# A change to a kernel

A Trainium2 kernel in Tile. Each change is traced through the code before it is run; then its result is given, and at the end why.

## The inputs

From the reference program:

~~~python
kernel_name = 'mk_decoder_preln_d1_seqx_r4_6cbac6'
~~~

The reference program's inputs, by name, type and shape:

~~~text
x: float32 [4, 512, 256]
ctx_1024: float32 [4, 1601, 256]
mask_BxSxS2_bk1: bool [4, 512, 1601]
L0_attn_W_in: float32 [1024, 256]
L0_attn_W_conv: float32 [512, 1, 4]
L0_attn_b_conv: float32 [512]
L0_attn_W_x: float32 [32, 512]
L0_attn_W_dt: float32 [512, 512]
L0_attn_b_dt: float32 [512]
L0_attn_W_out: float32 [256, 512]
L0_attn_A_log: float32 [512, 16]
L0_attn_D: float32 [512]
L0_xattn_Wq: float32 [256, 256]
L0_xattn_bq: float32 [256]
L0_xattn_Wk: float32 [256, 256]
L0_xattn_bk: float32 [256]
L0_xattn_Wv: float32 [256, 256]
L0_xattn_bv: float32 [256]
L0_xattn_Wo: float32 [256, 256]
L0_xattn_bo: float32 [256]
L0_ffn_Wg: float32 [8, 256]
L0_ffn_W1: float32 [8, 704, 256]
L0_ffn_W2: float32 [8, 704, 256]
L0_ffn_W3: float32 [8, 256, 704]
~~~

## The kernel

This version passes the check below. Parts that the changes do not touch are left out, as marked.

~~~python
from contextlib import ExitStack
import concourse.bass as bass
import concourse.tile as tile
from concourse import mybir
from concourse.bass import IndirectOffsetOnAxis
F32 = mybir.dt.float32
FPR = mybir.dt.float32r
BF = mybir.dt.bfloat16
U8 = mybir.dt.uint8
I32 = mybir.dt.int32
U32 = mybir.dt.uint32
AF = mybir.ActivationFunctionType
ALU = mybir.AluOpType
AX = mybir.AxisListType
PSUM = bass.MemoryType.PSUM
DRAM = bass.MemoryType.DRAM
MULT, ADD, SUB, MAX, MIN = ALU.mult, ALU.add, ALU.subtract, ALU.max, ALU.min
NB, S, D, DI, NS = 4, 512, 256, 512, 16
CK, WIN = 1601, 512
NE, H = 8, 704
T = NB * S
CAP, NTL = 640, 5
XGR = 2048
ROW = D + 2
# ... lines 25 to 27 left out
def body(tc, x, ctx, mask, small, bo, winT, wdtT, wxB, woutT, wqT, wkT, wv, woT, wgT, w12, w3, out):
    nc = tc.nc
    V, G, A, P, SP = nc.vector, nc.gpsimd, nc.scalar, nc.tensor, nc.sync
    main = ExitStack()
    dp = main.enter_context(tc.tile_pool(name="dram", bufs=1, space=DRAM))
    x2d = dp.tile([T, D], F32, name="x2d")
    xg = dp.tile([NE * XGR, ROW], F32, name="xg")
# ... lines 35 to 38 left out
    sb = phF.enter_context(tc.tile_pool(name="sb", bufs=1, side="right"))
    ss = phS.enter_context(tc.tile_pool(name="ss", bufs=1, side="left"))
    psm = phF.enter_context(tc.tile_pool(name="psm", bufs=3, space=PSUM))
    pst = phF.enter_context(tc.tile_pool(name="pst", bufs=2, space=PSUM))
    psb = phS.enter_context(tc.tile_pool(name="psb", bufs=3, space=PSUM))
    def wt(shape, name, pool=ss):
        return pool.tile(shape, F32, tag=name, name=name)
    A.preload_act_table_set("natural_log_exp_and_others")
    xt, xf = {}, {}
    def load_x(b, to, name):
# ... lines 49 to 64 stand in the diff
    SP.dma_start(w_q, wqT)
    w_k = ct([128, 2, D], F32, "w_k")
    SP.dma_start(w_k, wkT)
    w_g = ct([128, 2, NE], F32, "w_g")
    SP.dma_start(w_g, wgT)
    ident = ct([128, 128], F32, "ident")
    G.memset(ident, 1.0)
    G.affine_select(ident, ident, [[-1, 128]], ALU.is_equal, 0.0, base=0, channel_multiplier=1)
    half = ct([128, 4], F32, "half")
    G.memset(half, -0.5)
    negA = ct([128, 4, NS], F32, "negA")
    A.activation(negA.rearrange("p a b -> p (a b)"), sm[:, C_ALOG:C_ALOG + 64], AF.Exp)
    V.tensor_scalar(negA.rearrange("p a b -> p (a b)"), negA.rearrange("p a b -> p (a b)"), -1.0, None, MULT)
    flags = ct([128, 24], F32, "flags")
    G.memset(flags, 0.0)
    ones_bf = ct([128, 128], BF, "ones_bf")
    G.memset(ones_bf, 1.0)
    tri_bf = ct([128, 128], BF, "tri_bf")
    G.affine_select(tri_bf, ones_bf, [[1, 128]], ALU.is_gt, 0.0, base=0, channel_multiplier=-1)
    negi_bf = ct([128, 128], BF, "negi_bf")
    G.memset(negi_bf, NEG)
    G.affine_select(negi_bf, negi_bf, [[-1, 128]], ALU.is_equal, 0.0, base=0, channel_multiplier=1)
    iota8 = ct([128, 8], F32, "iota8")
    G.iota(iota8, [[1, 8]], base=0, channel_multiplier=0, allow_small_or_imprecise_dtypes=True)
    base8 = ct([128, 8], F32, "base8")
    G.iota(base8, [[XGR, 8]], base=0, channel_multiplier=0, allow_small_or_imprecise_dtypes=True)
    tokid = ct([128, 16], I32, "tokid")
    G.iota(tokid, [[128, 16]], base=0, channel_multiplier=1)
    kc1 = ct([128, 13], F32, "kc1")
    G.iota(kc1, [[-128, 13]], base=2048, channel_multiplier=-1, allow_small_or_imprecise_dtypes=True)
    kc2 = ct([128, 13], F32, "kc2")
    G.iota(kc2, [[128, 13]], base=1, channel_multiplier=1, allow_small_or_imprecise_dtypes=True)
    macc = ct([128, NE], BF, "macc")
    G.memset(macc, 0.0)
    wvo = ct([128, 2, D], F32, "wvo")
    bob = ct([128, D], F32, "bob")
    def cp(eng, o, i):
        if eng == "a":
            A.activation(o, i, AF.Identity)
        elif eng == "v":
            V.tensor_copy(o, i)
        else:
            G.tensor_copy(o, i)
    def mm_ps(name):
# ... lines 109 to 115 stand in the diff
    for e in range(NE):
        SP.dma_start(xg[e * XGR:e * XGR + CAP, :].rearrange("(j p) d -> p j d", p=128), fill)
    SP.dma_start(out[T:T + CAP, :].rearrange("(j p) d -> p j d", p=128), fill[:, :, 0:D])
    wvt = sb.tile([128, 2, D], F32, tag="fx", bufs=4, name="wvt")
    SP.dma_start(wvt, wv)
    wot = sb.tile([128, 2, D], F32, tag="fx", bufs=4, name="wot")
    SP.dma_start(wot, woT)
    bor = sb.tile([1, D], F32, tag="bor", name="bor")
    SP.dma_start(bor, bo)
    onesr = sb.tile([1, 128], F32, tag="onesr", name="onesr")
    G.memset(onesr, 1.0)
    def prep_w():
        ps = mm_ps("ps_wvo")
# ... lines 129 to 134 left out
        for c in range(2):
            V.tensor_copy(bvb[:, c, :], sm[:, C_BV + c:C_BV + c + 1].to_broadcast([128, 128]))
        ps = mm_ps("ps_bo")
# ... lines 138 to 141 left out
    def rstd_of(var, n):
        t = sb.tile([128, n], F32, tag=f"rs{n}", bufs=3, name="rs")
        V.tensor_scalar(t, var, EPS, None, ADD)
        r = sb.tile([128, n], F32, tag=f"rr{n}", bufs=3, name="rr")
        G.tensor_tensor(r, t, half[:, 0:n], ALU.pow)
# ... lines 147 to 151 left out
    def ln(dst, src):
# ... lines 153 to 155 left out
        V.tensor_scalar(dst, src, mv[:, 0:1], r, SUB, MULT)
    st8 = {}
    def a_steps(b):
        d = st8.setdefault(b, {})
        xn = {}
        def s_ln(tt):
            def f():
                xn[tt] = sb.tile([128, D], F32, tag="xn", bufs=4, name=f"xn{b}_{tt}")
                ln(xn[tt], xt[b][:, tt, :])
            return f
        def s_tp():
            d["xnT"] = sb.tile([128, 2, S], F32, tag="fx", bufs=4, name=f"xnT{b}")
            for c in range(2):
                ps = tp_ps(f"ps_xnT{b}{c}")
                for tt in range(4):
                    P.transpose(ps[:, tt * 128:(tt + 1) * 128], xn[tt][:, c * 128:(c + 1) * 128], ident)
                cp("a" if c else "v", d["xnT"][:, c, :], ps)
        def s_in(j):
            def f():
# ... lines 175 to 183 stand in the diff
                    o = d["xs"][:, j, :]
                    w = C_WCONV + 4 * j
                    A.activation(o, ps, AF.Identity, bias=sm[:, C_BCONV + j:C_BCONV + j + 1], scale=sm[:, w + 3:w + 4])
                    for s in range(1, 4):
                        V.scalar_tensor_tensor(o[:, s:], ps[:, 0:S - s], sm[:, w + 3 - s:w + 4 - s], o[:, s:], MULT, ADD)
            return f
        def s_silu():
            for k in ("xs", "sr"):
                f = d[k].rearrange("p a b -> p (a b)")
                A.activation(f, f, AF.Silu)
        def s_B():
            d["B"] = ss.tile([128, 4, NS], F32, tag="B", bufs=2, name=f"B{b}")
            ps = tp_ps(f"ps_B{b}")
            for tt in range(4):
                for k in range(4):
                    P.matmul(ps[:, tt * NS:(tt + 1) * NS], d["xs"][:, k, tt * 128:(tt + 1) * 128], w_xB[:, k, :],
                             start=k == 0, stop=k == 3)
            cp("v", d["B"].rearrange("p a b -> p (a b)"), ps[:, 0:64])
        def s_dt(h):
            def f():
                if h == 0:
                    d["dt"] = ss.tile([128, 4, S], F32, tag="dt", bufs=2, name=f"dt{b}")
# ... lines 206 to 214 stand in the diff
            def f():
                z = d["zb"].rearrange("p a b -> p (a b)")
                t = d["dt"][:, 2 * h:2 * h + 2, :].rearrange("p a b -> p (a b)")
                xs = d["xs"][:, 2 * h:2 * h + 2, :].rearrange("p a b -> p (a b)")
                G.tensor_scalar(t, z, 40.0, -1e30, MIN, MAX)
                A.activation(t, t, AF.Exp)
                A.activation(t, t, AF.Ln, bias=1.0)
                V.tensor_tensor(t, t, z, MAX)
                V.tensor_tensor(z, t, xs, MULT)
            return f
        def s_uT(h):
            def f():
                if h == 0:
                    d["uT"] = ss.tile([128, 4, DI], F32, tag="uT", bufs=2, name=f"uT{b}")
                for q in range(2):
                    ps = tp_ps(f"ps_uT{b}{h}{q}")
                    for i in range(2):
                        for j in range(2):
                            tt = 2 * q + i
                            P.transpose(ps[:, (2 * i + j) * 128:(2 * i + j + 1) * 128], d["zb"][:, j, tt * 128:(tt + 1) * 128], ident)
                    cp("a" if q else "v", d["uT"][:, 2 * q:2 * q + 2, h * 256:(h + 1) * 256], ps.rearrange("p (a b) -> p a b", a=2))
            return f
        return [s_ln(t) for t in range(4)] + [s_tp] + [s_in(j) for j in range(8)] + [s_silu, s_B] + [
# ... lines 238 to 246 stand in the diff
        for tt in range(4):
            t = ss.tile([128, DI], F32, tag="bt", bufs=5, name=f"bt{b}_{n}_{tt}")
            eng = BENG[cnt[0] % len(BENG)]
            cnt[0] += 1
            sc = d["B"][:, tt, n:n + 1]
            if eng == "a":
                A.activation(t, d["uT"][:, tt, :], AF.Copy, scale=sc)
            elif eng == "g":
                G.tensor_scalar(t, d["uT"][:, tt, :], sc, 1.0, MULT, MULT)
            else:
                V.tensor_scalar(t, d["uT"][:, tt, :], sc, None, MULT)
            bt.append(t)
        for j in range(4):
            ps = psb.tile([128, 512], F32, tag="b", name=f"ps_b{b}_{n}_{j}")
            for tt in range(4):
                P.transpose(ps[:, tt * 128:(tt + 1) * 128], bt[tt][:, j * 128:(j + 1) * 128], ident)
            V.tensor_tensor_scan(a[:, j, :], a[:, j, :], ps, 0.0, MULT, ADD)
        if n == 0:
            d["S"] = ss.tile([128, 4, S], F32, tag="S", bufs=2, name=f"S{b}")
# ... lines 266 to 317 stand in the diff
                ps = tp_ps(f"ps_cxT{b}{c}")
                for kc in range(4):
                    P.transpose(ps[:, kc * 128:(kc + 1) * 128], d["cx"][:, kc, c * 128:(c + 1) * 128], ident)
                cp("a" if c else "v", d["cxT"][:, c, :], ps)
        def s_K(j):
            def f():
                if j == 0:
                    d["KT"] = sb.tile([128, 2, WIN], F32, tag="KT", name=f"KT{b}")
                ps = mm_ps(f"ps_K{b}{j}")
                for c in range(2):
                    P.matmul(ps, w_k[:, c, j * 128:(j + 1) * 128], d["cxT"][:, c, :], start=c == 0, stop=c == 1)
                A.activation(d["KT"][:, j, :], ps, AF.Identity, bias=sm[:, C_BK + j:C_BK + j + 1])
            return f
        def s_V(h):
            def f():
                if h == 0:
                    d["VT"] = sb.tile([128, 4, D], F32, tag="VT", name=f"VT{b}")
                ps = mm_ps(f"ps_V{b}{h}")
                for i in range(2):
                    kc = 2 * h + i
                    for c in range(2):
                        P.matmul(ps[:, i * D:(i + 1) * D], d["cxT"][:, c, kc * 128:(kc + 1) * 128], wvo[:, c, :],
                                 start=c == 0, stop=c == 1)
# ... lines 341 to 353 stand in the diff
            def f():
                if tt == 0:
                    d["mv2"] = sb.tile([128, 4, 2], F32, tag="mv2", name=f"mv2{b}")
                ps = mm_ps(f"ps_out{b}{tt}")
                for j in range(4):
                    P.matmul(ps[:, 0:D], d["S"][:, j, tt * 128:(tt + 1) * 128], w_out[:, j, :], start=j == 0, stop=j == 3)
                x2 = xf[b][:, tt, :]
                V.tensor_tensor(x2, ps[:, 0:D], x2, ADD)
                r0 = b * S + tt * 128
                SP.dma_start(x2d[r0:r0 + 128, :], x2)
                stats(d["mv2"][:, tt, :], x2)
            return f
        def s_ln2():
            r = rstd_of(d["mv2"][:, :, 1], 4)
            for tt in range(4):
                d[f"x2n{tt}"] = sb.tile([128, D], F32, tag="xn", bufs=4, name=f"x2n{b}{tt}")
                V.tensor_scalar(d[f"x2n{tt}"], xf[b][:, tt, :], d["mv2"][:, tt, 0:1], r[:, tt:tt + 1], SUB, MULT)
        def s_tp():
            d["x2T"] = sb.tile([128, 2, S], F32, tag="fx", bufs=4, name=f"x2T{b}")
            for c in range(2):
                ps = tp_ps(f"ps_x2T{b}{c}")
                for tt in range(4):
                    P.transpose(ps[:, tt * 128:(tt + 1) * 128], d[f"x2n{tt}"][:, c * 128:(c + 1) * 128], ident)
                cp("a" if c else "v", d["x2T"][:, c, :], ps)
        def s_Q(j):
            def f():
                if j == 0:
                    d["QT"] = sb.tile([128, 2, S], F32, tag="fx", bufs=4, name=f"QT{b}")
                ps = mm_ps(f"ps_Q{b}{j}")
                for c in range(2):
                    P.matmul(ps, w_q[:, c, j * 128:(j + 1) * 128], d["x2T"][:, c, :], start=c == 0, stop=c == 1)
                A.activation(d["QT"][:, j, :], ps, AF.Identity, bias=sm[:, C_BQ + j:C_BQ + j + 1])
            return f
        def s_att(qt):
            def f():
                ps = mm_ps(f"ps_s{b}{qt}")
                for c in range(2):
                    P.matmul(ps, d["QT"][:, c, qt * 128:(qt + 1) * 128], d["KT"][:, c, :], start=c == 0, stop=False)
                P.matmul(ps, negi_bf, d["mw"][:, qt, :], start=False, stop=True)
                nm = sb.tile([128, 3], F32, tag="nm", bufs=3, name=f"nm{b}{qt}")
                V.tensor_reduce(nm[:, 0:1], ps, AX.X, MAX, negate=True)
                V.tensor_scalar(flags[:, 4 + 4 * b + qt:5 + 4 * b + qt], nm[:, 0:1], 5e8, None, ALU.is_gt)
                p = sb.tile([128, WIN], F32, tag="p", bufs=2, name=f"p{b}{qt}")
                A.activation(p, ps, AF.Exp, bias=nm[:, 0:1], accum_out=nm[:, 1:2])
                V.reciprocal(nm[:, 2:3], nm[:, 1:2])
                pp = tp_ps(f"ps_p{b}{qt}")
                for kc in range(4):
                    P.transpose(pp[:, kc * 128:(kc + 1) * 128], p[:, kc * 128:(kc + 1) * 128], ident)
                pT = sb.tile([128, WIN], F32, tag="pT", bufs=2, name=f"pT{b}{qt}")
                cp("a", pT, pp)
                po = mm_ps(f"ps_o{b}{qt}")
                for kc in range(4):
                    P.matmul(po[:, 0:D], pT[:, kc * 128:(kc + 1) * 128], d["VT"][:, kc, :], start=kc == 0, stop=kc == 3)
                x3 = sb.tile([128, D], F32, tag="x3", bufs=2, name=f"x3{b}{qt}")
                V.scalar_tensor_tensor(x3, po[:, 0:D], nm[:, 2:3], xf[b][:, qt, :], MULT, ADD)
                r0 = b * S + qt * 128
                SP.dma_start(out[r0:r0 + 128, :], x3)
                d[f"x3{qt}"] = x3
                if qt % 2 == 0:
                    d["mv3"] = sb.tile([128, 2, 2], F32, tag="mv3", bufs=2, name=f"mv3{b}{qt}")
                stats(d["mv3"][:, qt % 2, :], x3)
            return f
        def s_rows(g):
            def f():
                r = rstd_of(d["mv3"][:, :, 1], 2)
                rows = sb.tile([128, 2, 2, ROW], F32, tag="rows", bufs=2, name=f"rows{b}{g}")
                d["rows"] = rows
                pg = tp_ps(f"ps_g{b}{g}")
                for i in range(2):
                    qt = 2 * g + i
                    V.tensor_scalar(rows[:, i, :, 0:D], d[f"x3{qt}"].unsqueeze(1).to_broadcast([128, 2, D]),
                                    d["mv3"][:, i, 0:1], r[:, i:i + 1], SUB, MULT)
                    pt = tp_ps(f"ps_x3T{b}{qt}")
                    for c in range(2):
                        P.transpose(pt[:, c * 128:(c + 1) * 128], rows[:, i, 0, c * 128:(c + 1) * 128], ident)
                    xT = sb.tile([128, 2, 128], F32, tag="xT", bufs=2, name=f"xT{b}{qt}")
                    cp("a", xT.rearrange("p a b -> p (a b)"), pt[:, 0:256])
                    for c in range(2):
                        P.matmul(pg[:, i * NE:(i + 1) * NE], xT[:, c, :], w_g[:, c, :], start=c == 0, stop=c == 1)
                sc = sb.tile([128, 2, NE], F32, tag="sc", bufs=2, name=f"sc{b}{g}")
                V.tensor_copy(sc.rearrange("p a b -> p (a b)"), pg[:, 0:2 * NE])
                d["sc"] = sc
            return f
        def s_route(g):
            def f():
# ... lines 439 to 447 left out
                V.tensor_tensor(oh, iota8.unsqueeze(1).to_broadcast([128, 4, NE]),
                                ixf.rearrange("p a b -> p (a b)").unsqueeze(2).to_broadcast([128, 4, NE]), ALU.is_equal)
                oh4 = oh.rearrange("p (a b) e -> p a b e", a=2)
                m = sb.tile([128, 2, NE], BF, tag="m", bufs=2, name=f"m{b}{g}")
                V.tensor_tensor(m, oh4[:, :, 0, :], oh4[:, :, 1, :], ADD)
                pr = tp_ps(f"ps_r{b}{g}")
                for i in range(2):
                    o = pr[:, i * NE:(i + 1) * NE]
                    P.matmul(o, tri_bf, m[:, i, :], start=True, stop=False)
                    P.matmul(o, ones_bf, macc, start=False, stop=i == 0)
                    if i:
                        P.matmul(o, ones_bf, m[:, 0, :], start=False, stop=True)
                for i in range(2):
                    V.tensor_tensor(macc, macc, m[:, i, :], ADD)
                rk = sb.tile([128, 2, NE], F32, tag="rk", bufs=2, name=f"rk{b}{g}")
                V.tensor_tensor(rk, pr[:, 0:2 * NE].rearrange("p (a e) -> p a e", a=2),
                                base8.unsqueeze(1).to_broadcast([128, 2, NE]), ADD)
                V.tensor_tensor(oh4, oh4, rk.unsqueeze(2).to_broadcast([128, 2, 2, NE]), MULT)
                sl = sb.tile([128, 4], F32, tag="sl", bufs=2, name=f"sl{b}{g}")
                V.tensor_reduce(sl, oh, AX.X, ADD)
# ... lines 468 to 471 left out
                V.tensor_copy(rows[:, :, :, D + 1].bitcast(I32), tokid[:, t0:t0 + 2].unsqueeze(2).to_broadcast([128, 2, 2]))
                for i in range(2):
                    for k in range(2):
                        n = 2 * i + k
                        ins = G.indirect_dma_start(xg[:, :], IndirectOffsetOnAxis(ap=si[:, n:n + 1], axis=0), rows[:, i, k, :], None)
                        tc.declare_no_dep(ins.ins, group="xg", reason="the rows differ")
                        tc.add_to_no_dep_group("xg", ins.ins)
            return f
        L += [s_y(j) for j in range(4)] + [s_out(t) for t in range(4)] + [s_ln2, s_tp, s_Q(0), s_Q(1)]
        for g in range(2):
            L += [s_att(2 * g), s_att(2 * g + 1), s_rows(g), s_route(g)]
        return L
# ... lines 484 to 493 stand in the diff
            F = f_steps(b - 1)
            for f in F[0:4]:
                f()
            lists.append((F[4:], 0.0, 14.0))
        if b + 1 < NB:
            lists.append((a_steps(b + 1), 0.5, 13.5))
        lists.append((k_steps(b), 2.0, 15.0))
        side = sorted(((t0 + (t1 - t0) * i / len(L), k, i, f) for k, (L, t0, t1) in enumerate(lists) for i, f in enumerate(L)),
                      key=lambda v: v[:3])
        for n in range(NS):
            s_n(b, n)
            while side and side[0][0] <= n:
                side.pop(0)[3]()
        for v in side:
            v[3]()
    load_x(NB - 1, xf, "xf")
    F = f_steps(NB - 1)
    for f in F[0:8]:
# ... lines 512 to 514 left out
    mw = mo.enter_context(tc.tile_pool(name="mw", bufs=1, side="left"))
    for f in F[8:]:
        f()
    ps = tp_ps("ps_tot")
    P.matmul(ps[:, 0:NE], ones_bf, macc, start=True, stop=True)
    tot = sb.tile([128, NE], F32, tag="tot", name="tot")
    V.tensor_scalar(tot, ps[:, 0:NE], CAP + 0.5, None, ALU.is_gt)
    V.tensor_reduce(flags[:, 20:21], tot, AX.X, MAX)
    fm = sb.tile([128, 1], F32, tag="fm", name="fm")
    V.tensor_reduce(fm, flags, AX.X, MAX)
    ps = tp_ps("ps_fl")
    P.transpose(ps[0:1, 0:128], fm, ident)
    bad_f = ct([1, 1], F32, "bad_f")
    V.tensor_reduce(bad_f, ps[0:1, 0:128], AX.X, MAX)
    bad_i = ct([1, 1], I32, "bad_i")
    V.tensor_copy(bad_i, bad_f)
    HT = CAP // 2
    def split(hi, lo, src):
        A.activation(hi, src, AF.Copy)
        V.tensor_tensor(lo, src, hi.bitcast(F32), SUB)
    def load_w(e):
        wa = mw.tile([128, 2, 2 * H], F32, tag="wa", bufs=2, name=f"wa{e}")
        for c in range(2):
            SP.dma_start(wa[:, c, :], w12[e, :, c, :])
        wb = mw.tile([128, 6, D], F32, tag="wb", bufs=2, name=f"wb{e}")
        SP.dma_start(wb, w3[e])
        return wa, wb
    def load_x_rows(e):
        xr = mx_.tile([128, NTL, ROW], F32, tag="xr", bufs=2, name=f"xr{e}")
        SP.dma_start(xr, xg[e * XGR:e * XGR + CAP, :].rearrange("(j p) d -> p j d", p=128))
        return xr
    ld, lx, pr = {}, {}, {}
    def prep_steps(e):
        d = pr[e] = {}
        def s_wa(c, h):
            def f():
                if c == 0 and h == 0:
                    d["wah"] = mw.tile([128, 2, 2 * H], FPR, tag="wah", bufs=2, name=f"wah{e}")
                    d["wal"] = mw.tile([128, 2, 2 * H], FPR, tag="wal", bufs=2, name=f"wal{e}")
                cs = slice(h * 768, min(2 * H, h * 768 + 768))
                split(d["wah"][:, c, cs], d["wal"][:, c, cs], ld[e][0][:, c, cs])
            return f
        def s_wb(h):
            def f():
                if h == 0:
                    d["wbh"] = mw.tile([128, 6, D], FPR, tag="wbh", bufs=2, name=f"wbh{e}")
                    d["wbl"] = mw.tile([128, 6, D], FPR, tag="wbl", bufs=2, name=f"wbl{e}")
                hs = slice(h * 3, h * 3 + 3)
                split(d["wbh"][:, hs, :], d["wbl"][:, hs, :], ld[e][1][:, hs, :])
            return f
        def s_x(j):
            def f():
                if j == 0:
                    d["xh"] = mx_.tile([128, 2, CAP], FPR, tag="xh", bufs=2, name=f"xh{e}")
                    d["xl"] = mx_.tile([128, 2, CAP], FPR, tag="xl", bufs=2, name=f"xl{e}")
                xr = lx[e]
                ps = py.tile([128, 512], F32, tag="y", name=f"ps_xe{e}{j}")
                for c in range(2):
                    P.transpose(ps[:, c * 128:(c + 1) * 128], xr[:, j, c * 128:(c + 1) * 128], ident)
                pv = ps[:, 0:256].rearrange("p (a b) -> p a b", a=2)
                cs = slice(j * 128, (j + 1) * 128)
                A.activation(d["xh"][:, :, cs], pv, AF.Copy)
                V.tensor_tensor(d["xl"][:, :, cs], pv, d["xh"][:, :, cs].bitcast(F32), SUB)
            return f
        W = [s_wa(0, 0), s_wa(1, 0), s_wa(0, 1), s_wa(1, 1), s_wb(0), s_wb(1)]
        X = [s_x(j) for j in range(NTL)]
        return W, X
# ... lines 582 to 590 left out
    def expert_steps(e):
        L = []
        d = pr[e]
        def s_h(hc):
            def f():
                if hc == 0:
                    d["gh"] = mx_.tile([128, 6, CAP], FPR, tag="gh", bufs=1, name=f"gh{e}")
                    d["gl"] = mx_.tile([128, 6, CAP], FPR, tag="gl", bufs=1, name=f"gl{e}")
                gh, gl = d["gh"], d["gl"]
                pg_ = pg.tile([128, 2, 512], F32, tag="g", name=f"ps_g{e}{hc}")
                three(pg_, d, slice(hc * 256, hc * 256 + 128))
                sg = mx_.tile([128, CAP], F32, tag="sg", bufs=2, name=f"sg{e}{hc}")
                g = mx_.tile([128, CAP], F32, tag="gg", bufs=2, name=f"gg{e}{hc}")
                if hc < 5:
                    pu = pg.tile([128, 2, 512], F32, tag="g", name=f"ps_u{e}{hc}")
                    three(pu, d, slice(hc * 256 + 128, hc * 256 + 256))
                    A.activation(v2(sg), pg_[:, :, 0:HT], AF.Silu)
                    V.tensor_tensor(v2(g), pu[:, :, 0:HT], v2(sg), MULT)
                    A.activation(gh[:, hc, :], g, AF.Copy)
                    V.tensor_tensor(gl[:, hc, :], g, gh[:, hc, :].bitcast(F32), SUB)
                else:
                    A.activation(v2(sg)[0:64], pg_[0:64, :, 0:HT], AF.Silu)
                    V.tensor_tensor(v2(g)[0:64], pg_[64:128, :, 0:HT], v2(sg)[0:64], MULT)
                    A.activation(gh[0:64, hc, :], g[0:64, :], AF.Copy)
                    V.tensor_tensor(gh[64:128, hc, :], g[0:64, :], gh[0:64, hc, :].bitcast(F32), SUB)
            return f
        def s_y(j):
            def f():
                gh, gl, wbh, wbl, xr = d["gh"], d["gl"], d["wbh"], d["wbl"], lx[e]
                ps = py.tile([128, 512], F32, tag="y", name=f"ps_y{e}{j}")
                cs = slice(j * 128, (j + 1) * 128)
                k = 0
                for hc in range(5):
                    for gg, ww in ((gh, wbh), (gh, wbl), (gl, wbh)):
                        P.matmul(ps[:, 0:D], gg[:, hc, cs], ww[:, hc, :], start=k == 0, stop=False)
                        k += 1
                P.matmul(ps[:, 0:D], gh[:, 5, cs], wbh[:, 5, :], start=False, stop=False)
                P.matmul(ps[:, 0:D], gh[0:64, 5, cs], wbl[0:64, 5, :], start=False, stop=True)
                y = mx_.tile([128, D], F32, tag="y", bufs=6, name=f"y{e}{j}")
                V.tensor_scalar(y, ps[:, 0:D], xr[:, j, D:D + 1], None, MULT)
                i = G.indirect_dma_start(out[:, :], IndirectOffsetOnAxis(ap=xr[:, j, D + 1:D + 2].bitcast(U32), axis=0), y, None,
                                         compute_op=ADD, bounds_check=T + CAP - 1, oob_is_err=True)
                tc.declare_no_dep(i.ins, group=f"y{e}", reason="the rows of one expert differ")
                tc.add_to_no_dep_group(f"y{e}", i.ins)
# ... lines 635 to 645 left out
    py = mo.enter_context(tc.tile_pool(name="py", bufs=2, space=PSUM))
# ... lines 647 to 649 left out
    for e in range(NE):
        L = expert_steps(e)
# ... lines 652 to 669 left out
    def general():
        with tc.tile_pool(name="gk", bufs=1) as gk, tc.tile_pool(name="gs", bufs=2) as gs, \
                tc.tile_pool(name="gpm", bufs=4, space=PSUM) as gpm, tc.tile_pool(name="gpt", bufs=2, space=PSUM) as gpt:
            KC = 13
# ... lines 674 to 687 left out
            for b in range(NB):
                cx = gk.tile([128, KC, D], F32, tag="cx", name="cx")
# ... lines 690 to 698 left out
                KT = gk.tile([128, 2, KC * 128], F32, tag="KT", name="KT")
                VT = gk.tile([128, KC, D], F32, tag="VT", name="VT")
                for j in range(2):
                    for k in range(0, KC * 128, 416):
                        ps = gpm.tile([128, 512], F32, tag="mm", name="mm")
# ... lines 704 to 707 left out
                    ps = gpm.tile([128, 512], F32, tag="mm", name="mm")
# ... lines 709 to 711 left out
                with tc.For_i(0, S, 128) as i:
                    x2 = gs.tile([128, D], F32, tag="x2", name="x2")
                    SP.dma_start(x2, x2d[bass.ds(i + b * S, 128), :])
                    mk = gs.tile([128, CK], U8, tag="mk", name="mk")
# ... lines 716 to 722 left out
                        ps = gpm.tile([128, 512], F32, tag="mm", name="mm")
# ... lines 724 to 727 left out
                    V.tensor_scalar(nmk, mk, -1.0, 1.0, MULT, ADD)
                    s = gk.tile([128, KC * 128], F32, tag="s", name="s")
                    for k in range(0, CK, 512):
                        w = min(512, CK - k)
                        ps = gpm.tile([128, 512], F32, tag="mm", name="mm")
                        for c in range(2):
                            P.matmul(ps[:, 0:w], QT[:, c, :], KT[:, c, k:k + w], start=c == 0, stop=c == 1)
                        V.tensor_tensor(s[:, k:k + w], ps[:, 0:w], nmk[:, k:k + w], MULT)
                        V.scalar_tensor_tensor(s[:, k:k + w], mk[:, k:k + w], NEG, s[:, k:k + w], MULT, ADD)
                    nm = gs.tile([128, 3], F32, tag="nm", name="nm")
                    V.tensor_reduce(nm[:, 0:1], s[:, 0:CK], AX.X, MAX, negate=True)
                    A.activation(s[:, 0:CK], s[:, 0:CK], AF.Exp, bias=nm[:, 0:1], accum_out=nm[:, 1:2])
                    G.memset(s[:, CK:], 0.0)
# ... lines 741 to 745 left out
                    po = gpm.tile([128, 512], F32, tag="mm", name="po")
                    for kc in range(KC):
                        P.matmul(po[:, 0:D], pT[:, kc, :], VT[:, kc, :], start=kc == 0, stop=kc == KC - 1)
                    acc = gs.tile([128, D], F32, tag="acc", name="acc")
                    V.scalar_tensor_tensor(acc, po[:, 0:D], nm[:, 2:3], x2, MULT, ADD)
                    x3n = gs.tile([128, D], F32, tag="xn", name="x3n")
                    norm(x3n, acc)
                    x3T = gs.tile([128, 2, 128], F32, tag="xT", name="x3T")
                    turn(x3T.rearrange("p a b -> p (a b)"), x3n, 2)
                    ps = gpm.tile([128, 512], F32, tag="mm", name="mm")
# ... lines 756 to 767 left out
                    V.tensor_scalar(wd, iota8, ixf[:, 0:1], mx[:, 0:1], ALU.is_equal, MULT)
                    V.tensor_scalar(w1, iota8, ixf[:, 1:2], mx[:, 1:2], ALU.is_equal, MULT)
                    V.tensor_tensor(wd, wd, w1, ADD)
                    for e in range(NE):
                        wa = gs.tile([128, 2, 2 * H], F32, tag="wa", name="wa")
                        SP.dma_start(wa, w12[e])
                        wb = gs.tile([128, 6, D], F32, tag="wb", name="wb")
                        SP.dma_start(wb, w3[e])
                        py = gpt.tile([128, 512], F32, tag="y", bufs=1, name="py")
                        for hc in range(6):
                            n = 128 if hc < 5 else 64
                            pp = gpm.tile([128, 512], F32, tag="mm", name="pp")
# ... lines 780 to 782 left out
                                pu = gpm.tile([128, 512], F32, tag="mm", name="pu")
# ... lines 784 to 789 left out
                            A.activation(g[0:n, :], pp[0:n, 0:128], AF.Silu)
                            V.tensor_tensor(g[0:n, :], up, g[0:n, :], MULT)
                            P.matmul(py[:, 0:D], g[0:n, :], wb[0:n, hc, :], start=hc == 0, stop=hc == 5)
                        V.scalar_tensor_tensor(acc, py[:, 0:D], wd[:, e:e + 1], acc, MULT, ADD)
                    SP.dma_start(out[bass.ds(i + b * S, 128), :], acc)
    bad = nc.values_load(bad_i[0:1, 0:1], min_val=0, max_val=1)
# ... lines 796 to 798 left out
def layout(i):
    import numpy as np
    def pm(a, n):
        return np.ascontiguousarray(a.reshape(n, 128, -1).transpose(1, 0, 2))
    def col(v):
        return v.reshape(-1, 128).T
    small = np.concatenate([
        col(i["L0_attn_b_conv"]),
        i["L0_attn_W_conv"].reshape(4, 128, 4).transpose(1, 0, 2).reshape(128, 16),
        i["L0_attn_A_log"].reshape(4, 128, 16).transpose(1, 0, 2).reshape(128, 64),
        col(i["L0_attn_D"]), col(i["L0_attn_b_dt"]), col(i["L0_xattn_bq"]), col(i["L0_xattn_bk"]), col(i["L0_xattn_bv"]),
    ], axis=1)
    w1, w2 = i["L0_ffn_W1"].transpose(0, 2, 1), i["L0_ffn_W2"].transpose(0, 2, 1)
    both = np.concatenate([np.concatenate([w1[:, :, h:h + 128], w2[:, :, h:h + 128]], axis=2) for h in range(0, H, 128)], axis=2)
    w12 = np.ascontiguousarray(both.reshape(8, 2, 128, 2 * H).transpose(0, 2, 1, 3))
    w3 = i["L0_ffn_W3"].transpose(0, 2, 1)
    w3 = np.concatenate([w3, w3[:, 640:704]], axis=1).reshape(8, 6, 128, D).transpose(0, 2, 1, 3)
    return {
        "x": np.ascontiguousarray(i["x"].reshape(T, D)),
        "ctx": np.ascontiguousarray(i["ctx_1024"]),
# ... lines 819 to 825 stand in the diff
        "w12": w12, "w3": np.ascontiguousarray(w3),
    }
def kernel(**inputs):
# ... lines 829 to 835 stand in the diff
    with tile.TileContext(nc, schedule_with_timeline_sim=True) as tc:
        body(tc, out=out, **args)
    r = run_bass_kernel_spmd(nc, [arrays], core_ids=[0])
    return r.results[0]["out"][:T].reshape(NB, S, D)
~~~

## The check

Each version is built for the chip and then run in the instruction-level simulator with its race detector on. The run must end, and the outputs must be finite and agree with the reference within bounds. A version can fail by a data race, a semaphore race, a deadlock, NaN or inf, wrong values, a read of memory that it has not written, or a refusal by the build. The simulator fills memory that was never written with NaN and refuses most reads of bytes that still belong to an earlier tile. Tile gives a tile its slot at its first write; tiles of one tag take their slots in the order in which the code first writes them, while other ready work may be reordered; a deadlock over slots is found when the kernel is built. The race detector takes semaphore waits and drains, with what follows from them, as order. Queue order serves between TensorE's matmuls and transposes, except in the row-tile case below; on another engine it does not order a compute instruction's write after an earlier compute instruction's read, whatever the distance. It also counts as data races, when nothing orders them, two engines on one PSUM bank and 32-partition quadrant, reads included; two matmuls from different row tiles of one tiling mode into one bank and quadrant; and two Pool instructions in which different Q7 cores both read or both write the same 16 partitions, the cores being counted from each operand's start partition. A wait on an engine's compute instruction covers its earlier compute instructions. Most reads of SBUF or PSUM bytes last written under another tensor's name are refused, padding included.

## Change 1, to the kernel above

~~~diff
--- before.py
+++ after.py
@@ -49,16 +49,10 @@
         to[b] = sb.tile([128, 4, D], F32, tag="xt", bufs=2, name=f"{name}{b}")
         SP.dma_start(to[b], x[b * S:(b + 1) * S, :].rearrange("(c p) d -> p c d", p=128))
     load_x(0, xt, "xa")
-    w_in = wt([128, 2, 1024], "w_in")
-    for j in range(2):
-        SP.dma_start(w_in[:, :, j * 512:(j + 1) * 512], winT[:, :, j * 512:(j + 1) * 512])
     sm = ct([128, C_END], F32, "sm")
     SP.dma_start(sm, small)
-    w_dt = wt([128, 4, 512], "w_dt")
-    SP.dma_start(w_dt, wdtT)
     w_xB = wt([128, 4, 16], "w_xB")
     SP.dma_start(w_xB, wxB)
-    load_x(1, xt, "xa")
     w_out = wt([128, 4, D], "w_out", sb)
     SP.dma_start(w_out, woutT)
     w_q = ct([128, 2, D], F32, "w_q")
@@ -109,7 +103,7 @@
         return psm.tile([128, 512], F32, tag="mm", name=name)
     def tp_ps(name):
         return pst.tile([128, 512], F32, tag="tp", name=name)
-    fill = ss.tile([128, NTL, ROW], F32, tag="a", bufs=3, name="fill")
+    fill = ss.tile([128, NTL, ROW], F32, tag="a", bufs=4, name="fill")
     G.memset(fill, 0.0)
     for j in range(NTL):
         G.iota(fill[:, j, D + 1:D + 2].bitcast(I32), [[0, 1]], base=T + j * 128, channel_multiplier=1)
@@ -175,9 +169,11 @@
                 if j == 0:
                     d["xs"] = ss.tile([128, 4, S], F32, tag="xs", bufs=1, name=f"xs{b}")
                     d["sr"] = ss.tile([128, 4, S], F32, tag="sr", bufs=2, name=f"sr{b}")
+                w_in = ss.tile([128, 2, 128], F32, tag="w_in", bufs=3, name=f"w_in{b}{j}")
+                SP.dma_start(w_in, winT[j])
                 ps = mm_ps(f"ps_in{b}{j}")
                 for c in range(2):
-                    P.matmul(ps, w_in[:, c, j * 128:(j + 1) * 128], d["xnT"][:, c, :], start=c == 0, stop=c == 1)
+                    P.matmul(ps, w_in[:, c, :], d["xnT"][:, c, :], start=c == 0, stop=c == 1)
                 if j >= 4:
                     cp("a", d["sr"][:, j - 4, :], ps)
                 else:
@@ -206,9 +202,11 @@
                 d["zb"] = ss.tile([128, 2, S], F32, tag="zb", bufs=1, name=f"zb{b}{h}")
                 for i in range(2):
                     j = 2 * h + i
+                    w_dt = ss.tile([128, 4, 128], F32, tag="w_dt", bufs=2, name=f"w_dt{b}{j}")
+                    SP.dma_start(w_dt, wdtT[j])
                     ps = mm_ps(f"ps_dt{b}{j}")
                     for k in range(4):
-                        P.matmul(ps, w_dt[:, k, j * 128:(j + 1) * 128], d["xs"][:, k, :], start=k == 0, stop=k == 3)
+                        P.matmul(ps, w_dt[:, k, :], d["xs"][:, k, :], start=k == 0, stop=k == 3)
                     V.tensor_scalar(d["zb"][:, i, :], ps, sm[:, C_BDT + j:C_BDT + j + 1], None, ADD)
             return f
         def s_sp(h):
@@ -238,9 +236,13 @@
             s_dt(0), s_sp(0), s_uT(0), s_dt(1), s_sp(1), s_uT(1)]
     BENG = "aagaaga"
     cnt = [0]
+    ACC = "ssdddddddddddddd"
     def s_n(b, n):
         d = st8[b]
-        a = ss.tile([128, 4, S], F32, tag="a", bufs=3, name=f"a{b}_{n}")
+        if n == 1:
+            a = d["S1"] = ss.tile([128, 4, S], F32, tag="S1", bufs=1, name=f"S1{b}")
+        else:
+            a = ss.tile([128, 4, S], F32, tag="a", bufs=4, name=f"a{b}_{n}")
         for j in range(4):
             A.activation(a[:, j, :], d["dt"][:, j, :], AF.Exp, scale=negA[:, j, n:n + 1])
         bt = []
@@ -266,52 +268,62 @@
             for j in range(4):
                 V.scalar_tensor_tensor(d["S"][:, j, :], d["xs"][:, j, :], sm[:, C_D + j:C_D + j + 1], a[:, j, :], MULT, ADD)
         else:
-            s = d["S"].rearrange("p a b -> p (a b)")
-            G.tensor_tensor(s, s, a.rearrange("p a b -> p (a b)"), ADD)
+            def flat(t):
+                return t.rearrange("p a b -> p (a b)")
+            def acc(eng, o, i):
+                if eng == "d":
+                    G.dma_start(o, i, accum_op=ADD)
+                else:
+                    {"g": G, "v": V}[eng].tensor_tensor(o, o, i, ADD)
+            if n > 1:
+                acc(ACC[n], flat(d["S1" if n % 2 else "S"]), flat(a))
+            if n == NS - 1 and b < NB - 1:
+                acc("d", flat(d["S"]), flat(d["S1"]))
+    k0 = []
+    def windows():
+        cs = sb.tile([128, NB, 13], F32, tag="cs", name="cs")
+        for b in range(NB):
+            mk = ss.tile([128, 4, CK + 3], U8, tag="a", bufs=4, name=f"mk{b}")
+            G.memset(mk[:, :, CK:], 1)
+            SP.dma_start(mk[:, :, 0:CK], mask[b * S:(b + 1) * S, :].rearrange("(c p) k -> p c k", p=128))
+            mi = mk.bitcast(I32)
+            for i, j in ((0, 1), (2, 3), (0, 2)):
+                V.tensor_tensor(mi[:, i, :], mi[:, i, :], mi[:, j, :], ALU.bitwise_and)
+            mb = ss.tile([128, 13 * 128], BF, tag="a", bufs=4, name=f"mb{b}")
+            G.memset(mb[:, CK:], 1.0)
+            A.activation(mb[:, 0:CK], mk[:, 0, 0:CK], AF.Copy)
+            ps = tp_ps(f"ps_cnt{b}")
+            for kc in range(13):
+                P.matmul(ps[:, kc:kc + 1], mb[:, kc * 128:(kc + 1) * 128], ones_bf[:, 0:1], start=True, stop=True)
+            V.tensor_copy(cs[:, b, :], ps[:, 0:13])
+        t = sb.tile([128, 2, NB, 13], F32, tag="kt", name="kt")
+        for i, kc in enumerate((kc1, kc2)):
+            V.scalar_tensor_tensor(t[:, i, :, :], cs, 127.5, kc.unsqueeze(1).to_broadcast([128, NB, 13]), ALU.is_lt, MULT)
+        m = sb.tile([128, 2 * NB], F32, tag="km", name="km")
+        V.tensor_reduce(m, t.rearrange("p a b c -> p (a b) c"), AX.X, MAX)
+        r = sb.tile([1, 4, NB], F32, tag="kr", name="kr")
+        for h in range(2):
+            ps = tp_ps(f"ps_k{h}")
+            for i in range(NB):
+                P.transpose(ps[0:1, i * 128:(i + 1) * 128], m[:, h * NB + i:h * NB + i + 1], ident)
+            V.tensor_reduce(r[:, h, :], ps[0:1, :].rearrange("p (a b) -> p a b", a=NB), AX.X, MAX)
+        V.tensor_scalar(r[:, 2, :], r[:, 0, :], -1.0, 2048.0, MULT, ADD)
+        V.tensor_scalar(r[:, 2, :], r[:, 2, :], float(CK - WIN), None, MIN)
+        V.tensor_tensor(r[:, 3, :], r[:, 1, :], r[:, 2, :], SUB)
+        V.tensor_scalar(flags[0:1, 0:NB], r[:, 3, :], WIN + 0.5, None, ALU.is_gt)
+        ki = sb.tile([1, NB], I32, tag="ki", name="ki")
+        V.tensor_copy(ki, r[:, 2, :])
+        for b in range(NB):
+            k0.append(nc.values_load(ki[0:1, b:b + 1], min_val=0, max_val=CK - WIN,
+                                     engines=[mybir.EngineType.SP, mybir.EngineType.Pool]))
     def k_steps(b):
         L = []
         d = st8.setdefault(b, {})
-        def s_cnt(qt):
-            def f():
-                if qt == 0:
-                    d["cs"] = sb.tile([128, 13], F32, tag="cs", name=f"cs{b}")
-                ps = tp_ps(f"ps_cnt{b}{qt}")
-                for h, (c0, c1) in enumerate(((0, 6), (6, 13))):
-                    m = sb.tile([128, 7 * 128], BF, tag="mk", bufs=2, name=f"mk{b}{qt}{h}")
-                    w = min(CK, c1 * 128) - c0 * 128
-                    if h:
-                        G.memset(m[:, w:7 * 128], 1.0)
-                    G.dma_start(m[:, 0:w], mask[b * S + qt * 128:b * S + (qt + 1) * 128, c0 * 128:c0 * 128 + w])
-                    for kc in range(c0, c1):
-                        P.matmul(ps[:, kc:kc + 1], m[:, (kc - c0) * 128:(kc - c0 + 1) * 128], ones_bf[:, 0:1], start=True, stop=True)
-                if qt == 0:
-                    V.tensor_copy(d["cs"], ps[:, 0:13])
-                else:
-                    V.tensor_tensor(d["cs"], ps[:, 0:13], d["cs"], ADD)
-            return f
         def s_win():
-            t = sb.tile([128, 2, 13], F32, tag="kt", name=f"kt{b}")
-            V.scalar_tensor_tensor(t[:, 0, :], d["cs"], S - 0.5, kc1, ALU.is_lt, MULT)
-            V.scalar_tensor_tensor(t[:, 1, :], d["cs"], S - 0.5, kc2, ALU.is_lt, MULT)
-            m = sb.tile([128, 2], F32, tag="km", name=f"km{b}")
-            V.tensor_reduce(m, t, AX.X, MAX)
-            ps = tp_ps(f"ps_k{b}")
-            for i in range(2):
-                P.transpose(ps[0:1, i * 128:(i + 1) * 128], m[:, i:i + 1], ident)
-            r = sb.tile([1, 4], F32, tag="kr", name=f"kr{b}")
-            V.tensor_reduce(r[:, 0:2], ps[0:1, 0:256].rearrange("p (a b) -> p a b", a=2), AX.X, MAX)
-            V.tensor_scalar(r[:, 2:3], r[:, 0:1], -1.0, 2048.0, MULT, ADD)
-            V.tensor_scalar(r[:, 2:3], r[:, 2:3], float(CK - WIN), None, MIN)
-            V.tensor_tensor(r[:, 3:4], r[:, 1:2], r[:, 2:3], SUB)
-            V.tensor_scalar(flags[0:1, b:b + 1], r[:, 3:4], WIN + 0.5, None, ALU.is_gt)
-            ki = sb.tile([1, 1], I32, tag="ki", bufs=2, name=f"ki{b}")
-            V.tensor_copy(ki, r[:, 2:3])
-            k0 = nc.values_load(ki[0:1, 0:1], min_val=0, max_val=CK - WIN,
-                                engines=[mybir.EngineType.SP, mybir.EngineType.Pool])
             d["cx"] = sb.tile([128, 4, D], F32, tag="fx", bufs=4, name=f"cx{b}")
-            SP.dma_start(d["cx"], ctx[b, bass.ds(k0, WIN), :].rearrange("(c p) d -> p c d", p=128))
+            SP.dma_start(d["cx"], ctx[b, bass.ds(k0[b], WIN), :].rearrange("(c p) d -> p c d", p=128))
             d["mw"] = sb.tile([128, 4, WIN], BF, tag="mw", name=f"mw{b}")
-            G.dma_start(d["mw"], mask[b * S:(b + 1) * S, bass.ds(k0, WIN)].rearrange("(c p) k -> p c k", p=128))
+            G.dma_start(d["mw"], mask[b * S:(b + 1) * S, bass.ds(k0[b], WIN)].rearrange("(c p) k -> p c k", p=128))
         def s_cT():
             d["cxT"] = sb.tile([128, 2, WIN], F32, tag="fx", bufs=4, name=f"cxT{b}")
             for c in range(2):
@@ -341,13 +353,15 @@
                 V.tensor_tensor(d["VT"][:, 2 * h:2 * h + 2, :], ps.rearrange("p (a b) -> p a b", a=2),
                                 bob.unsqueeze(1).to_broadcast([128, 2, D]), ADD)
             return f
-        L += [s_cnt(q) for q in range(4)] + [s_win, s_cT] + [s_K(0), s_K(1), s_V(0), s_V(1)]
+        L += [s_win, s_cT] + [s_K(0), s_K(1), s_V(0), s_V(1)]
         return L
     def f_steps(b):
         L = []
         d = st8[b]
         def s_y(j):
             def f():
+                if b == NB - 1:
+                    V.tensor_tensor(d["S"][:, j, :], d["S"][:, j, :], d["S1"][:, j, :], ADD)
                 V.tensor_tensor(d["S"][:, j, :], d["S"][:, j, :], d["sr"][:, j, :], MULT)
             return f
         def s_out(tt):
@@ -484,10 +498,11 @@
     for f in a_steps(0):
         f()
     prep_w()
+    windows()
     for b in range(NB):
         if b > 0:
             load_x(b - 1, xf, "xf")
-        if b > 0 and b + 1 < NB:
+        if b + 1 < NB:
             load_x(b + 1, xt, "xa")
         lists = []
         if b > 0:
@@ -819,7 +834,8 @@
         "mask": np.ascontiguousarray(i["mask_BxSxS2_bk1"].reshape(T, CK)),
         "small": np.ascontiguousarray(small),
         "bo": i["L0_xattn_bo"].reshape(1, D),
-        "winT": pm(i["L0_attn_W_in"].T, 2), "wdtT": pm(i["L0_attn_W_dt"].T, 4),
+        "winT": np.ascontiguousarray(i["L0_attn_W_in"].reshape(8, 128, 2, 128).transpose(0, 3, 2, 1)),
+        "wdtT": np.ascontiguousarray(i["L0_attn_W_dt"].reshape(4, 128, 4, 128).transpose(0, 3, 2, 1)),
         "wxB": pm(i["L0_attn_W_x"][16:32].T, 4), "woutT": pm(i["L0_attn_W_out"].T, 4),
         "wqT": pm(i["L0_xattn_Wq"].T, 2), "wkT": pm(i["L0_xattn_Wk"].T, 2),
         "wv": pm(i["L0_xattn_Wv"], 2), "woT": pm(i["L0_xattn_Wo"].T, 2), "wgT": pm(i["L0_ffn_Wg"].T, 2),
@@ -829,7 +845,7 @@
     import numpy as np
     import concourse.bacc as bacc
     from concourse.bass_utils import run_bass_kernel_spmd
-    nc = bacc.Bacc("TRN2", target_bir_lowering=False, num_devices=1)
+    nc = bacc.Bacc("TRN2", target_bir_lowering=False, num_devices=1, dynamic_dma_scratch_size=8192)
     arrays = layout({k: np.asarray(v) for k, v in inputs.items()})
     args = {n: nc.dram_tensor(n, a.shape, mybir.dt.from_np(a.dtype), kind="ExternalInput").ap() for n, a in arrays.items()}
     out = nc.dram_tensor("out", (T + CAP, D), F32, kind="ExternalOutput").ap()
~~~

### Trace

1. Hunks in order.
 - Weights: resident `w_in`, `w_dt` and the early `load_x(1, ...)` go.
 - `fill`: tag "a" grows from 3 to 4 slots.
 - `s_in`/`s_dt`: per-step tiles `w_in` (3 slots) and `w_dt` (2 slots), loaded from `winT[j]` and `wdtT[j]`.
 - `s_n`: n=1 writes a new tile `S1` (1 slot), and n>1 adds by Pool DMA with `accum_op=ADD`.
 - `windows()`: counts masks for all four batches and fills `k0`.
 - `k_steps`: four `s_cnt` steps go, so the list shrinks.
 - `s_y`: for the last batch, a Vector add of `S1`.
 - Driver: `windows()` is called, and `load_x(b + 1)` also runs at b=0.
 - `layout`: new `winT`, `wdtT`. Bacc: `dynamic_dma_scratch_size=8192`.

2. Weight layouts. `W_in` as (8,128,2,128), transposed (0,3,2,1), gives `winT[j][p,c,m] = W_in[128j+m, 128c+p]`. The tile is [128,2,128] and the matmul takes `w_in[:, c, :]`, so the shapes and values match the old slice `j*128:(j+1)*128`. `wdtT[j]` is [128,4,128] by the same reading. Each tile is written by its DMA before the matmul reads it.

3. `xt` order, 2 slots: xa0, xa1 (now at b=0), xf0 and xa2 at b=1. `a_steps(1)` runs in the side lists of b=0, after the load. The order of first writes is unchanged from the old code.

4. Accumulation. n=0 writes S, n=1 scans straight into S1, n=2 adds to S, n=3 to S1, n=15 to S1; then `S += S1` for b<3, and `s_y` adds for b=3. All sixteen terms are counted once. Could two read-modify-write DMAs overlap? The Trainium skill's DMA page warns that an accumulate can lose another write landing between its read and write, and says to wait on the earlier semaphore. Consecutive adds into S are writes to one tile, and Tile generates the wait for that write-after-write. The operands are SBUF fp32 issued from Pool, the side on which the skill puts accumulating DMAs. "s" in `ACC` is never used, since `if n > 1` guards the call.

5. `windows()`. `mk` is 4*1604 = 6416 bytes and `mb` 3328, both within the 8192-byte slot "a". `G.memset(mk[:, :, CK:], 1)` writes the three pad bytes, the DMA the other 1601. The 401 int32 words per row are therefore fully written before the ANDs. The pairs (0,1), (2,3), (0,2) leave the AND of all four rows in row 0. `mb[:, CK:]` is set to 1.0, so columns 1601..1663 count 128. The test `< 127.5` replaces `< 511.5` on the sum; for a 0/1 mask they agree. Shapes: `t` [128,2,4,13], `m` [128,8], `r` [1,4,4], `ki` [1,4]. The transposes fill 4*128 = 512 columns, one bank. Nothing fails here.

6. Space. ss loses 16384 bytes and gains 8192 + 8192 + 3072 + 4096, a net 7168. sb loses the 3584-byte `mk` tag and gains a few hundred bytes. The smaller scratch argument points the other way. The total cannot be formed from the printed lines.

7. Side-list times, at position `t0 + (t1 - t0) * i / len(L)`. The removed `s_cnt` steps change `len(L)` for `k_steps`, while its span stays 2.0 to 15.0.
 - Old list, 10 entries, step 1.3: s_win 7.2, s_cT 8.5, K0 9.8, K1 11.1, V0 12.4, V1 13.7.
 - New list, 6 entries, step 2.167: s_win 2.0, s_cT 4.17, K0 6.33, K1 8.5, V0 10.67, V1 12.83.
 - `F[4:]`, 16 entries, step 0.875: s_tp 4.375, Q0 5.25, att0 7.0, att1 7.875, att2 10.5, att3 11.375.
 - `a_steps`, 21 entries, step 0.619: s_tp 2.98, s_in up to 7.93, s_dt(0) 9.79, s_dt(1) 11.64.

8. Tag "fx", 4 slots, at b=1: cx 2.0, xnT 2.98, cxT 4.17, x2T 4.375, QT 5.25. QT is the fifth and needs cx back; cx is last read in s_cT at 4.17, earlier in the code. This tag makes progress.

9. Tags "KT" and "VT" have one slot each: the pool `sb` has `bufs=1` and neither tile() call gives `bufs`. At b=1, `KT1` is written by `k_steps(1)`, while `KT0` is read by `P.matmul(ps, d["QT"]..., d["KT"]...)` in att0..att3 of `f_steps(0)`. `VT0` is read by the `po` matmuls of the same steps. So `A.activation(d["KT"][:, j, :], ps, ...)` for batch 1 cannot start until att3 of batch 0 has read KT0, and the V-step's `V.tensor_tensor(d["VT"]...)` cannot start until att3's `po` has read VT0. Does anything else release them? No: att3 is their last reader.

10. What do the blocked steps hold? `mm_ps` draws from `psm`, tag "mm", `bufs=3`. Order of first writes in "mm" at b=1 from 6.33 on, with the remaining `ps_in` and `ps_dt` tiles in between:
 - ps_K1_0 (6.33): its evacuation waits for KT0, so it holds one slot.
 - ps_s, ps_o of att0 and att1 (7.0, 7.875): pass through the other two.
 - ps_K1_1 (8.5): evacuates into the same KT1, so two slots are held.
 - ps_dt (9.79), then ps_s and ps_o of att2 (10.5): pass through the third.
 - ps_V1_0 (10.67): evacuates into VT1, which waits for VT0. Three slots are held.
 - ps_s of att3 (11.375): needs a slot of "mm".

11. Can att3 overtake ps_V1_0? Tiles of one tag are first written in code order, so its scores tile comes after ps_V1_0. All three slots then wait on att3, and att3 waits on a slot. The cycle is KT1/VT1 → att3(0) → "mm" slot → K1/V1 evacuation.

12. Old order as a control: K0 at 9.8 and K1 at 11.1 held two slots, att3 at 11.375 used the third, and V0 came at 12.4, after att3 had its tiles. So the old spacing avoided the cycle, and the shorter list moves V0 ahead of att3 (10.67 < 11.375).

13. Remaining places. `S1` has one slot; S1 of b+1 waits for the DMA `S += S1` of b, earlier in the code. `s_y` runs in `F[0:8]`, before the later part of the tail. Four register values stay live on SP and Pool; the Trainium skill does not say how many fit.

14. Weighing: the slot cycle in "mm" holds on every schedule that keeps one tag's first writes in code order, and it is met at b=1 while the build orders instructions. The unformed space total and the register count are only possibilities. The forecast is a deadlock over slots, found at build.

Verdict before the run: it deadlocks (chance of passing: 6 in 100).

### Result

The version deadlocked.

~~~text
DeadlockException: Deadlock detected!
Tile mw1_1579 (needed by I-1580, InstDMACopy from kernel.py::326) is waiting for a slot of tag 'mw' of pool 'sb' (bufs=1); all of that tag's slots are held by mw0_683.
Tile xa3_2577 (needed by I-2578, InstDMACopy from kernel.py::50) is waiting for a slot of tag 'xt' of pool 'sb' (bufs=2); all of that tag's slots are held by xf0_1391, xf1_2575.
Tile KT1_1895 (needed by I-1899, InstActivation from kernel.py::341) is waiting for a slot of tag 'KT' of pool 'sb' (bufs=1); all of that tag's slots are held by KT0_955.
Tile w_in33_3022 (needed by I-3023, InstDMACopy from kernel.py::173) is waiting for a slot of tag 'w_in' of pool 'ss' (bufs=3); all of that tag's slots are held by w_in30_2888, w_in31_2948, w_in32_2970.
Tile w_dt30_3365 (needed by I-3366, InstDMACopy from kernel.py::206) is waiting for a slot of tag 'w_dt' of pool 'ss' (bufs=2); all of that tag's slots are held by w_dt22_2356, w_dt23_2364.
Tile VT1_2269 (needed by I-2275, InstTensorTensor from kernel.py::353) is waiting for a slot of tag 'VT' of pool 'sb' (bufs=1); all of that tag's slots are held by VT0_1178.
Tile ps_s03_2327 (needed by I-2328, InstMatmult from kernel.py::405) is waiting for a slot of tag 'mm' of pool 'psm' (bufs=3); all of that tag's slots are held by ps_K10_1896, ps_K11_2051, ps_V10_2270.
Tile a2_5_2897 (needed by I-2898, InstActivation from kernel.py::247) is waiting for a slot of tag 'a' of pool 'ss' (bufs=4); all of that tag's slots are held by a2_0_2583, a2_2_2693, a2_3_2765, a2_4_2836.
If the tiles on a line above must be live at the same time, raise bufs= for their tag or give some of them another tag.
  line 852, in kernel: with tile.TileContext(nc, schedule_with_timeline_sim=True) as tc:
~~~

## Trying a fix

Steps 7 to 11 found it: `ps_K10_1896`, `ps_K11_2051` and `ps_V10_2270` hold "mm" while `ps_s03_2327` waits, since `KT1_1895` and `VT1_2269` need att3. Starting `k_steps` at 7.2 restores V0 to 12.4, behind att3, without another slot.

~~~diff
--- before.py
+++ after.py
@@ -513,5 +513,5 @@
         if b + 1 < NB:
             lists.append((a_steps(b + 1), 0.5, 13.5))
-        lists.append((k_steps(b), 2.0, 15.0))
+        lists.append((k_steps(b), 7.2, 15.0))
         side = sorted(((t0 + (t1 - t0) * i / len(L), k, i, f) for k, (L, t0, t1) in enumerate(lists) for i, f in enumerate(L)),
                       key=lambda v: v[:3])
~~~

Six entries over 7.8 are 1.3 apart: s_win 7.2, s_cT 8.5, K0 9.8, K1 11.1, V0 12.4, V1 13.7. K0 and K1 hold two "mm" slots, att3 at 11.375 passes through the third, and its reads free KT0, VT0 and mw0. No bytes are added. The line for `a2_5_2897` may hide a second fault, and the accumulating DMAs and the four register values remain untested, but a pass is likelier than not. Chance of passing: 70 in 100.

The patched version passed the check.

The pass bears out that the positions of the K and V steps against att3 closed the cycle: the patch changes nothing but those of the `k_steps` list. It removes the deadlock at build, but the order still rests on computed positions, and the version was not run on a chip. It gives up the earlier start of the window loads: `s_win` returns from 2.0 to 7.2. A second slot for `VT` is another place to mend, untested and at the cost of space. The pass also answers the forecast's doubt over the `a` line; no second fault showed.

## Why change 1 failed

The deciding rule is the stated one that tiles of one tag are first written in code order, together with `bufs=3` for `mm` and the single slots of `KT` and `VT`. Before the change, the four `s_cnt` entries ahead of `s_win` kept the first V step behind att3 of the previous batch; nothing in the code states that order.

On a chip. The build stops while the instructions are being ordered, so no program exists and nothing reaches a chip.

The trace in hindsight. Steps 9 to 12 hold, and step 7's positions recount correctly.

Step 9 left out `mw`, another one-slot tag that the message lists; it holds no `mm` slot, so the cycle stands without it. The doubts of steps 6 and 13, space and live register values, were rated possible only; the patched version, which alters only one start time, keeps both and passes. Its pass also covers the accumulating DMAs of step 4 under the check.

To carry over. When entries are added to or removed from a list spread over a fixed span, recompute every position against the other lists. For each tile whose tag has no free slot, count the slots of other tags, PSUM included, held by work that waits for it. With one-slot tags such as `KT` and `VT`, the build deadlocks if that work holds every slot of a tag from which a reader of the earlier tile must still take one.
